# A change to a kernel

A Trainium2 kernel in raw Bass. Each change is traced through the code before it is run; then its result is given, and at the end why.

## The inputs

From the reference program:

~~~python
kernel_name = 'mk_rec_standalone_d1_rec_r8_c638b6'
~~~

The reference program's inputs, by name, type and shape:

~~~text
r_idx: int32 [2048, 26]
L0_rec_fm_emb: float32 [26, 12500, 16]
L0_rec_dnn_emb: float32 [26, 12500, 16]
L0_rec_lin_w: float32 [26, 12500]
L0_rec_fm_bias: float32 []
L0_rec_W1: float32 [416, 64]
L0_rec_b1: float32 [64]
L0_rec_W2: float32 [64, 32]
L0_rec_b2: float32 [32]
L0_rec_W3: float32 [32, 1]
L0_rec_b3: float32 [1]
L0_rec_Wf: float32 [2, 1]
L0_rec_bf: float32 [1]
~~~

## The kernel

This version passes the check below. Parts that the changes do not touch are left out, as marked.

~~~python
from contextlib import ExitStack
import concourse.bass as bass
from concourse import mybir
P = 128
F32 = mybir.dt.float32
BF16 = mybir.dt.bfloat16
I32 = mybir.dt.int32
U32 = mybir.dt.uint32
U8 = mybir.dt.uint8
ALU = mybir.AluOpType
ACT = mybir.ActivationFunctionType
AX = mybir.AxisListType
def deepfm_kernel(nc, r_idx, rows_dram, fm_bias, W1, b1, W2, b2, W3, b3, Wf, bf, out, V, DIRECT):
    B, F = r_idx.shape
    ROW = rows_dram.shape[1]
    D1, D2 = W2.shape
    E = W1.shape[0] // F
    TILES = B // P
    S = F - DIRECT
    DNN, FM, FM_LIN = slice(0, E), slice(E, 2 * E), slice(E, ROW)
    TERMS = E + 2
    WIDE = D1 + TERMS
    assert ROW == 2 * E + 1
    HT = 2
    NH = TILES // HT
    NG = NH // 2
    SPAN = HT * P
    HCELLS = S * HT
    CELLS = 2 * HCELLS
    TOP = 8
    SLOTS = 3 * TOP
    NS = NG * SLOTS
    COLS = 45
    GSTEP = COLS // NG
    GCOLS = GSTEP + 1
    PACE = 90
    WIN = 6
    REACH = 23
    VALUE_BITS = 14
    KEY = 1 << VALUE_BITS
    HALF_BITS = VALUE_BITS // 2
    HALF = 1 << HALF_BITS
    VALUES = 4
    FIELD_BITS = 5
    FIRST = 2
    assert V < KEY and CELLS * KEY < 1 << 24 and TILES % (2 * HT) == 0 and HT * P <= 256
    assert S <= 1 << FIELD_BITS and NH << FIELD_BITS <= 256 and NG * GSTEP + 1 == COLS
    assert FIRST + COLS <= SPAN and B * S + COLS * P < 1 << 24
    def low(c, h):
        return min(max((16 * c - PACE * h) // 4 - 1, 0), S - WIN)
    VISITS = [(c, h) for c in range(COLS) for h in range(NH)
              if c >= -(-PACE * h // 16) - 1 and 16 * c - PACE * h <= 4 * REACH]
    NV = len(VISITS)
    SLOT_OF = [VISITS.index((c, h)) for c in range(COLS) for h in [min(h for d, h in VISITS if d == c)]]
    LOWS = sorted({low(c, h) for c, h in VISITS})
    assert all(GSTEP * (h // 2) <= c < GSTEP * (h // 2) + GCOLS for c, h in VISITS)
    X_ROWS = TERMS + WIN * E
    LAND, X_DNN, X_FM = slice(0, ROW), slice(0, E), slice(E, 2 * E)
    X_SQ, X_SPREAD = ROW, slice(ROW + 1, ROW + 1 + WIN * E)
    TURN = slice(E, E + X_ROWS)
    SLOT = E + X_ROWS
    AT, DIR, DIR_TERMS = slice(0, S), slice(32, 32 + DIRECT * E), slice(32 + DIRECT * E, 32 + DIRECT * E + TERMS)
    DIR_SQ = DIR_TERMS.stop - 1
    D_ROWS = DIR_TERMS.stop
    assert S <= 32 and DIR_TERMS.start % 32 == 0 and D1 % 32 == 0 and D_ROWS <= P and X_ROWS <= P
    LAST_LAND = slice(D1 - E, D1 + E + 1)
    SINGLE_TILE = TILES - 2
    SINGLES = [(SINGLE_TILE, i) for i in range(3)]
    assert (1 + F * V) * ROW < 1 << 24
    BATCH = 32
    BY_ACT = 32
    PAIR = 2
    PIECES = [(HT * h, HT) for h in range(NH - 1)] + [(TILES - 2, 1), (TILES - 1, 1)]
    PARTS = PIECES
    EARLY = 4
    PAUSES = {19: [8, 9], 29: [10, 11], 39: [12, 13], COLS - 1: [14]}
    assert sum(PAUSES.values(), []) == list(range(HT * EARLY, TILES - 1))
    FETCHES, UNITS, waiting = [], [], []
    for d in range(EARLY):
        FETCHES += [("direct", t, i) for t in range(HT * d, HT * d + HT) for i in range(DIRECT)]
        UNITS += [("direct", d, [])]
    for c in range(COLS):
        FETCHES += [("column", c, 0)]
        waiting += [v for v in range(NV) if VISITS[v][0] == c]
        while len(waiting) >= PAIR or waiting and c == COLS - 1:
            UNITS += [("visits", 0, waiting[:PAIR])]
            waiting = waiting[PAIR:]
        for t in PAUSES.get(c, []):
            FETCHES += [("direct", t, i) for i in range(DIRECT)]
            UNITS += [("direct", d, []) for d, (first, n) in enumerate(PIECES) if first + n - 1 == t]
    FETCHES += [("direct", TILES - 1, i) for i in range(DIRECT)]
    FETCHES = [(kind, n, i) for kind, n, i in FETCHES if (n, i) not in SINGLES or kind == "column"]
    UNITS += [("direct", len(PIECES) - 1, []), ("field", TILES - 1, [])]
    N = len(UNITS)
    halves_of = [[PIECES[n][0] // HT] if kind == "direct" else [n // HT] if kind == "field" else
                 [VISITS[v][1] for v in vs] for kind, n, vs in UNITS]
    visit_units = [k for k in range(N) if UNITS[k][0] == "visits"]
    OPENS = [min(k for k in range(N) if h in halves_of[k]) for h in range(NH)]
    CLOSES = [max(k for k in range(N) if h in halves_of[k]) for h in range(NH)]
    LEFT_AT = 11
    LATE = 4
    FINAL = []
    for h in range(NH - 1):
        FINAL += [max([CLOSES[h]] + [k + 2 for k in FINAL[-1:]] + [LEFT_AT + 1])]
    FINAL += [N - 3, N - 1]
    assert sorted(set(FINAL)) == FINAL and UNITS[N - 3][1] == len(PIECES) - 2
    assert all(k + 3 <= N - 3 for k in FINAL[:-2])
    assert all(FINAL[h] < OPENS[h + 4] for h in range(NH - 4)) and OPENS[LATE] > LEFT_AT + 1
    AHEAD = 4
    with ExitStack() as ctx:
        def sb(name, shape, dt=F32):
            return ctx.enter_context(nc.sbuf_tensor(name, shape, dt))
        def bank(name):
            return ctx.enter_context(nc.psum_tensor(name, [P, 512], F32))
        def sem(name):
            return ctx.enter_context(nc.semaphore(name))
        ident = sb("ident", [P, P])
        direct_base = sb("direct_base", [P, DIRECT])
        key_base = sb("key_base", [P, CELLS])
        half_16 = sb("half_16", [P, NH])
        field_16 = sb("field_16", [P, S * HT])
        barrier_16 = sb("barrier_16", [P, NH, S, HT], U32)
        barrier_i = sb("barrier_i", [P, NH, S, HT], U32)
        barrier = sb("barrier", [P, NH, S, HT])
        sample_table = sb("sample_table", [P, SPAN])
        group_low = sb("group_low", [P, NG])
        group_32 = sb("group_32", [P, NG])
        own_no = sb("own_no", [P, 1], U32)
        later = sb("later", [P, P], BF16)
        ones_b = sb("ones_b", [P, P], BF16)
        ones = sb("ones", [P, 1])
        zero_row = sb("zero_row", [P, WIDE])
        w1_rows = sb("w1_rows", [S, E, D1])
        last_prod = sb("last_prod", [S, D1, E])
        last_squares = sb("last_squares", [S, E])
        w1_direct = sb("w1_direct", [D_ROWS, WIDE])
        w1_win = sb("w1_win", [X_ROWS, len(LOWS), WIDE])
        w2 = sb("w2", [D1, D2])
        w3 = sb("w3", [D2, 1])
        b1c = sb("b1c", [D1, 1])
        b2c = sb("b2c", [D2, 1])
        scal = sb("scal", [P, 5])
        fm_bias_c, b3_c, bf_c, wf0_c, wf1_c = (scal[:, i:i + 1] for i in range(5))
        const_c = sb("const_c", [P, 2])
        out_weights = sb("out_weights", [D2 + TERMS, 1])
        fm_ends = sb("fm_ends", [P, 2])
        fm_scale = sb("fm_scale", [P, 2])
        fm_shift = sb("fm_shift", [P, 2])
        idx_first = sb("idx_first", [P, HT, DIRECT], I32)
        idx = sb("idx", [P, TILES, F], I32)
        direct_wrap = sb("direct_wrap", [P, TILES, DIRECT])
        direct_value = sb("direct_value", [P, TILES, DIRECT])
        direct_row = sb("direct_row", [P, TILES, DIRECT], U32)
        single_word = sb("single_word", [P, len(SINGLES)], U32)
        single_byte = sb("single_byte", [P, len(SINGLES)], U32)
        single_at = sb("single_at", [1, len(SINGLES) * P], U32)
        capped = sb("capped", [P, NH, S, HT])
        value = sb("value", [P, NH, S, HT])
        own = sb("own", [P, NG, CELLS])
        pooled = sb("pooled", [P, NG, CELLS], BF16)
        own_count = sb("own_count", [P, NG])
        keys = sb("keys", [P, NG, CELLS])
        places = sb("places", [P, NG, CELLS])
        so_far = sb("so_far", [P, NG, CELLS])
        rests = [sb(f"rests{i}", [P, NG, CELLS]) for i in range(2)]
        top_key = sb("top_key", [P, NG, SLOTS])
        top_place = sb("top_place", [P, NG, SLOTS])
        place_i = sb("place_i", [P, NS], U32)
        slot_i = sb("slot_i", [P, NS], U32)
        col_i = sb("col_i", [P, NS], U32)
        key_i = sb("key_i", [P, NS], U32)
        cell_i = sb("cell_i", [P, NS], U32)
        local_i = sb("local_i", [P, NS], U32)
        field_i = sb("field_i", [P, NS], U32)
        tile_i = sb("tile_i", [P, NS], U32)
        second = sb("second", [P, NS])
        half_low = sb("half_low", [P, NS])
        half_field = sb("half_field", [P, NS])
        carried = sb("carried", [P, NS, VALUES], U32)
        lowest = sb("lowest", [P, NS])
        low_of = sb("low_of", [P, NS])
        beside = sb("beside", [P, NS])
        above = sb("above", [P, NS])
        within = sb("within", [P, NS])
        col_reached = sb("col_reached", [P, NS])
        col_of = sb("col_of", [P, NS])
        in_cols = sb("in_cols", [P, NS])
        to_slot = sb("to_slot", [P, NS, P], BF16)
        moved = sb("moved", [P, NS, VALUES * GCOLS], BF16)
        own_total = sb("own_total", [P, 1])
        placed_total = sb("placed_total", [P, 1])
        left_over = sb("left_over", [P, 1])
        left_i = sb("left_i", [1, 1], I32)
        got = sb("got", [P, NG, VALUES, GCOLS])
        got_place = sb("got_place", [P, COLS], U32)
        got_value = sb("got_value", [P, COLS])
        got_field_i = sb("got_field_i", [P, COLS], U32)
        got_half_i = sb("got_half_i", [P, COLS], U32)
        got_field = sb("got_field", [P, COLS])
        pool_row = sb("pool_row", [P, COLS], U32)
        sample = sb("sample", [P, COLS])
        pool = sb("pool", [P, NV, SLOT])
        squares = [sb(f"squares{i}", [P, PAIR, E]) for i in range(2)]
        to_sample = sb("to_sample", [P, AHEAD, PAIR, SPAN])
        direct = sb("direct", [P, TILES, DIRECT, ROW])
        last_field = sb("last_field", [P, ROW + 1])
        last_field_squares = sb("last_field_squares", [P, E])
        w1_field = sb("w1_field", [ROW + 1, WIDE])
        direct_wide = sb("direct_wide", [P, TILES, D_ROWS])
        direct_squares = sb("direct_squares", [P, HT, DIRECT, E])
        x = [sb(f"x{i}", [P, PAIR * SPAN]) for i in range(2)]
        field_no = sb("field_no", [P, S, HT])
        half_no = sb("half_no", [P, NG, CELLS])
        left_place = sb("left_place", [P, NG, CELLS], U32)
        left_col = sb("left_col", [P, NG, CELLS], U32)
        left_a = sb("left_a", [P, NG, CELLS])
# ... lines 217 to 222 left out
        LEFT_TILES = 2
# ... lines 224 to 232 left out
        sums_banks = [bank(f"sums{g}") for g in range(4)]
        xt = [bank(f"xt{i}") for i in range(2)]
        end_bank = bank("end_bank")
        tables = bank("tables")
        sample_no = tables[:, 0:SPAN]
        last_dnn = tables[0:S, SPAN:SPAN + E]
        field_is = [tables[:, SPAN + E + i * PAIR * WIN:SPAN + E + (i + 1) * PAIR * WIN].rearrange(
            "p (c w) -> p c w", w=WIN) for i in range(AHEAD)]
        after_ps, total_ps, temp_ps, to_col_ps = sums_banks
        left_ps = after_ps
        moved_banks = [*xt, end_bank, temp_ps]
        temp = temp_ps[:, 0:NG * CELLS].rearrange("p (g k) -> p g k", k=CELLS)
        temp_cells = temp_ps[:, 0:NG * CELLS].rearrange("p (h f q) -> p h f q", h=NH, q=HT)
# ... lines 246 to 248 left out
        def sums(h, rows, t, n):
            first = h // 4 * SPAN + t % HT * P
            return sums_banks[h % 4][rows, first:first + n * P]
        first_loaded = sem("first_loaded")
        idx_loaded = sem("idx_loaded")
# ... lines 254 to 292 left out
        sample_made = sem("sample_made")
# ... lines 294 to 297 left out
        turned = sem("turned")
        x_kept = sem("x_kept")
        first_done = sem("first_done")
        h1_kept = sem("h1_kept")
# ... lines 302 to 307 left out
        def fields_of(d):
            return DIRECT - (d == len(PIECES) - 1)
        row_bytes = rows_dram.rearrange("n r -> (n r)").unsqueeze(0).bitcast(U8)
        def fetch_singles(engine, start, stop):
            numbers = [engine.alloc_register(f"number{b}") for b in range(BATCH)]
            for j, (t, i) in enumerate(SINGLES):
                engine.wait_ge(single_made[j], 16)
                for first in range(start, stop, BATCH):
                    engine.load(numbers, single_at[:, j * P + first:j * P + first + BATCH])
                    for b in range(BATCH):
                        byte = bass.RuntimeValue.of_register_unchecked(numbers[b], min_val=0, max_val=4 * F * V * ROW)
                        engine.dma_start(direct[first + b:first + b + 1, t, i, :].bitcast(U8),
                                         row_bytes[:, bass.ds(byte, 4 * ROW)]).then_inc(single_landed[j], 16)
        def await_direct(engine, t, fields):
            singles = [j for j, (tile, i) in enumerate(SINGLES) if tile == t]
            engine.wait_ge(direct_landed[t], 16 * (fields - len(singles)))
            for j in singles:
                engine.wait_ge(single_landed[j], 16 * P)
        block = ctx.enter_context(nc.Block(no_gpsimd_drain=True))
        @block.sync
        def _(sp):
# ... lines 329 to 341 left out
            fetch_singles(sp, 0, P - BY_ACT)
            sp.wait_ge(y_kept, len(PARTS))
            sp.dma_start(out.rearrange("(p t) -> p t", p=P), y[:]).then_inc(stored, 16)
            sp.wait_ge(stored, 16)
        @block.gpsimd
        def _(gp):
# ... lines 348 to 368 left out
            def fetch(rows, numbers, semaphore):
                nc.gpsimd.indirect_dma_start(out=rows, out_offset=None, in_=rows_dram,
                                             in_offset=bass.IndirectOffsetOnAxis(ap=numbers, axis=0)
                                             ).then_inc(semaphore, 16)
            for kind, n, i in FETCHES:
                if kind == "direct":
                    if i == 0 and n in (0, HT):
                        gp.wait_ge(direct_made, 1 if n < HT else 2)
                    if (n, i) == (TILES - 1, DIRECT - 1):
# ... lines 378 to 380 left out
                else:
                    if n % GSTEP == 0 and n // GSTEP < NG:
                        gp.wait_ge(pool_made, n // GSTEP + 1)
                    fetch(pool[:, SLOT_OF[n], LAND], pool_row[:, n:n + 1], pool_landed[n])
# ... lines 385 to 400 left out
        def _(dve):
            steps = [0]
            def step(ins):
                ins.then_inc(step_done, 1)
                steps[0] += 1
            def settle():
                dve.wait_ge(step_done, steps[0])
            left_steps = [0]
            def left_step(ins):
                ins.then_inc(left_stepped, 1)
                left_steps[0] += 1
            def left_settle():
                dve.wait_ge(left_stepped, left_steps[0])
            def make_direct(ts, numbers):
                step(nc.vector.tensor_scalar(direct_wrap[:, ts], numbers, 0.0, float(V), ALU.is_lt, ALU.mult))
                settle()
                step(nc.vector.scalar_tensor_tensor(out=direct_value[:, ts], in0=numbers, scalar=float(V - 1),
                                                    in1=direct_wrap[:, ts], op0=ALU.min, op1=ALU.add))
                settle()
                n = ts.stop - ts.start
                nc.vector.scalar_tensor_tensor(
                    out=direct_row[:, ts], in0=direct_value[:, ts], scalar=0.0,
                    in1=direct_base[:].unsqueeze(1).broadcast_to([P, n, DIRECT]),
                    op0=ALU.max, op1=ALU.add).then_inc(direct_made, 1)
            def by_cell(t):
                return t[:].rearrange("p (g d) f q -> p g (d f q)", d=2)
            def by_group(t):
                return t[:].rearrange("p (g s) -> p g s", g=NG)
            def over_groups(table):
                return table.unsqueeze(1).broadcast_to([P, NG, CELLS])
            def over_halves(table):
                return table[:].rearrange("p f q -> p (f q)").unsqueeze(1).broadcast_to([P, NH, HCELLS])
            def by_half(t):
                return t[:].rearrange("p g (d k) -> p (g d) k", d=2)
# ... lines 435 to 450 left out
            nc.vector.memset(zero_row[:], 0.0).then_inc(zero_row_made, 1)
            nc.vector.memset(ones_b[:], 1.0)
            nc.vector.memset(direct_wide[:, TILES - 1, DIR.stop - E:DIR.stop], 0.0)
            nc.vector.memset(ones[:], 1.0)
# ... lines 455 to 525 left out
            settle()
            step(nc.vector.tensor_scalar(second[:], cell_i[:], float(HCELLS), None, ALU.is_ge))
            settle()
            step(nc.vector.scalar_tensor_tensor(out=local_i[:], in0=second[:], scalar=float(-HCELLS), in1=cell_i[:],
                                                op0=ALU.mult, op1=ALU.add))
            step(nc.vector.scalar_tensor_tensor(out=by_group(half_low), in0=by_group(second), scalar=-PACE / 4,
                                                in1=group_low[:].unsqueeze(2).broadcast_to([P, NG, SLOTS]),
                                                op0=ALU.mult, op1=ALU.add))
            step(nc.vector.scalar_tensor_tensor(out=by_group(half_field), in0=by_group(second),
                                                scalar=float(1 << FIELD_BITS),
                                                in1=group_32[:].unsqueeze(2).broadcast_to([P, NG, SLOTS]),
# ... lines 537 to 568 left out
            def make_moves(g):
# ... lines 570 to 573 left out
                step(nc.vector.tensor_tensor(to_col, col_of[:, mine].unsqueeze(2).broadcast_to([P, SLOTS, GCOLS]),
                                             numbers.unsqueeze(1).broadcast_to([P, SLOTS, GCOLS]), ALU.is_equal))
                nc.vector.tensor_tensor(to_slot[:, mine, :], slot_i[:, mine].unsqueeze(2).broadcast_to([P, SLOTS, P]),
                                        sample_no[:, 0:P].unsqueeze(1).broadcast_to([P, SLOTS, P]), ALU.is_equal
                                        ).then_inc(moves_made, 1)
# ... lines 579 to 667 left out
                    dve.wait_ge(left_w1_loaded, 16 * (f + 1))
                    left_step(nc.vector.tensor_tensor(left_squares[:], left_in[:, :, FM], left_in[:, :, FM], ALU.mult))
                    left_step(nc.vector.tensor_tensor(left_wide[:, :, D1:D1 + E + 1], left_wide[:, :, D1:D1 + E + 1],
                                                      left_in[:, :, FM_LIN], ALU.add))
                    left_settle()
                    left_step(nc.vector.tensor_reduce(left_square[:], left_squares[:], AX.X, ALU.add))
                    left_settle()
                    left_step(nc.vector.tensor_tensor(left_wide[:, :, WIDE - 1], left_wide[:, :, WIDE - 1],
                                                      left_square[:], ALU.add))
                    for t in range(0, TILES, LEFT_TILES):
                        ts = slice(t, t + LEFT_TILES)
                        left_step(nc.vector.tensor_tensor(
                            left_prod[:],
                            left_w1[:].rearrange("p e n -> p n e").unsqueeze(1).broadcast_to([P, LEFT_TILES, D1, E]),
                            left_in[:, ts, DNN].unsqueeze(2).broadcast_to([P, LEFT_TILES, D1, E]), ALU.mult))
                        left_settle()
                        left_step(nc.vector.tensor_reduce(left_first[:], left_prod[:], AX.X, ALU.add))
                        left_settle()
                        left_step(nc.vector.tensor_tensor(left_wide[:, ts, 0:D1], left_wide[:, ts, 0:D1], left_first[:],
                                                          ALU.add))
                        left_settle()
                    dve.sem_inc(left_added, 1)
            def make_ends():
                dve.wait_ge(small_loaded, 16 * 8)
                terms = slice(D1, D1 + TERMS)
                linear, square = ident[terms, WIDE - 2:WIDE - 1], ident[terms, WIDE - 1:WIDE]
                step(nc.vector.tensor_scalar(const_c[:, 0:1], b3_c, wf1_c, bf_c, ALU.mult, ALU.add))
                step(nc.vector.tensor_tensor(fm_ends[terms, 0:1], linear, square, ALU.add))
                step(nc.vector.scalar_tensor_tensor(out=fm_ends[terms, 1:2], in0=square, scalar=-0.5, in1=linear,
                                                    op0=ALU.mult, op1=ALU.add))
                step(nc.vector.tensor_tensor(out_weights[0:D2, :], w3[:], wf1_c[0:D2], ALU.mult))
                settle()
                step(nc.vector.tensor_scalar(fm_scale[terms, 0:1], fm_ends[terms, 0:1], -0.5, 0.5, ALU.mult, ALU.add))
                nc.vector.tensor_scalar(const_c[:, 1:2], fm_bias_c, wf0_c, const_c[:, 0:1], ALU.mult, ALU.add
                                        ).then_inc(const_made, 1)
                settle()
                step(nc.vector.tensor_tensor(fm_scale[terms, 1:2], fm_scale[terms, 0:1], wf0_c[terms], ALU.mult))
                step(nc.vector.tensor_tensor(fm_shift[terms, 0:1], fm_ends[terms, 1:2], wf0_c[terms], ALU.mult))
                settle()
            def match_samples(m):
                visits = UNITS[visit_units[m]][2]
                if m >= AHEAD:
                    dve.wait_ge(turned, visit_units[m - AHEAD] + 1)
                for j, v in enumerate(visits):
                    c, h = VISITS[v]
                    step(nc.vector.tensor_scalar(field_is[m % AHEAD][:, j, :], sample_no[:, 0:WIN], float(low(c, h)),
                                                 got_field[:, c:c + 1], ALU.add, ALU.is_equal))
                    ins = nc.vector.tensor_scalar(to_sample[:, m % AHEAD, j, :], sample_no, float(SPAN * h),
                                                  sample[:, c:c + 1], ALU.add, ALU.is_equal)
                ins.then_inc(sample_made, 1)
            def spread_fields(m):
                visits = UNITS[visit_units[m]][2]
                n, slots = len(visits), slice(visits[0], visits[-1] + 1)
                if m >= 2:
                    dve.wait_ge(squares_made, m - 1)
                for v in visits:
                    c, h = VISITS[v]
                    dve.wait_ge(pool_landed[c], 16)
                    if SLOT_OF[c] != v:
                        step(nc.vector.tensor_copy(pool[:, v, LAND], pool[:, v - 1, LAND]))
                settle()
                nc.vector.tensor_tensor(pool[:, slots, X_SPREAD].rearrange("p c (w e) -> p c w e", e=E),
                                        field_is[m % AHEAD][:, 0:n, :].unsqueeze(3).broadcast_to([P, n, WIN, E]),
                                        pool[:, slots, X_DNN].unsqueeze(2).broadcast_to([P, n, WIN, E]), ALU.mult
                                        ).then_inc(spread_made, 1)
                step(nc.vector.tensor_tensor(squares[m % 2][:, 0:n], pool[:, slots, X_FM], pool[:, slots, X_FM], ALU.mult))
                settle()
                nc.vector.tensor_reduce(pool[:, slots, X_SQ], squares[m % 2][:, 0:n], AX.X, ALU.add
                                        ).then_inc(squares_made, 1)
            def sum_direct(d):
                t, n = PIECES[d]
                ts = slice(t, t + n)
                if d:
                    dve.wait_ge(direct_summed, d)
                w = fields_of(d)
                for i in range(n):
                    await_direct(dve, t + i, w)
                step(nc.vector.tensor_tensor(direct_squares[:, 0:n, 0:w], direct[:, ts, 0:w, FM], direct[:, ts, 0:w, FM],
                                             ALU.mult))
                step(nc.vector.tensor_reduce(direct_wide[:, ts, DIR_TERMS.start:DIR_SQ],
                                             direct[:, ts, 0:w, FM_LIN].rearrange("p t i e -> p t e i"), AX.X, ALU.add))
                settle()
                nc.vector.tensor_reduce(direct_wide[:, ts, DIR_SQ],
                                        direct_squares[:, 0:n, 0:w].rearrange("p t i e -> p t (i e)"),
                                        AX.X, ALU.add).then_inc(direct_summed, 1)
            def square_field():
                dve.wait_ge(last_field_landed, 16)
                step(nc.vector.tensor_tensor(last_field_squares[:], last_field[:, FM], last_field[:, FM], ALU.mult))
                settle()
                nc.vector.tensor_reduce(last_field[:, ROW:ROW + 1], last_field_squares[:], AX.X, ALU.add
                                        ).then_inc(last_field_squared, 1)
            def end_fm(part):
                t, n = PARTS[part]
                h, at, terms = t // HT, slice(t * P, (t + n) * P), slice(D1, D1 + TERMS)
                dve.wait_ge(first_done, FINAL[part] + 1)
                step(nc.vector.tensor_scalar(fm_line[terms, at], sums(h, terms, t, n), fm_scale[terms, 1:2],
                                             fm_shift[terms, 0:1], ALU.mult, ALU.add))
                settle()
                nc.vector.tensor_tensor(ends[D2:D2 + TERMS, at], fm_line[terms, at], sums(h, terms, t, n), ALU.mult
                                        ).then_inc(fm_kept, 1)
            def unit(k):
                kind, n, visits = UNITS[k]
                if kind == "direct":
                    sum_direct(n)
                else:
                    m = visit_units.index(k)
                    spread_fields(m)
                    if m + 2 < len(visit_units):
                        match_samples(m + 2)
            for k in range(N - 2):
                if k == EARLY:
                    match_samples(0)
                    match_samples(1)
                unit(k)
                if k == EARLY + 2:
                    make_ends()
                if k == LEFT_AT:
                    dve.wait_ge(left_zeroed, 1)
                    left = dve.value_load(left_i[0:1, 0:1], min_val=0, max_val=B * S)
                    with dve.If(left > 0):
                        add_left()
                    dve.sem_inc(left_ready, 1)
                if k - 2 in FINAL:
                    end_fm(FINAL.index(k - 2))
            end_fm(len(PARTS) - 2)
            unit(N - 2)
            square_field()
            end_fm(len(PARTS) - 1)
        @block.tensor
        def _(pe):
            pe.wait_ge(ones_made, 1)
            pe.wait_ge(later_made, 2)
            pe.wait_ge(pooled_made, 1)
            cells = pooled[:].rearrange("p g k -> p (g k)")
            nc.tensor.matmul(after_ps[:, 0:NG * CELLS], lhsT=later[:], rhs=cells, start=True, stop=True
                             ).then_inc(counted, 1)
            nc.tensor.matmul(total_ps[:, 0:NG * CELLS], lhsT=ones_b[:], rhs=cells, start=True, stop=True
                             ).then_inc(counted, 1)
            pe.wait_ge(left_made, 1)
            nc.tensor.matmul(left_ps[0:1, 0:1], lhsT=left_over[:], rhs=ones[:], start=True, stop=True
                             ).then_inc(left_summed, 1)
            for g in range(NG):
                pe.wait_ge(moves_made, 2 * (g + 1))
                for s in range(SLOTS):
                    last = nc.tensor.matmul(moved_banks[g][:, 0:VALUES * GCOLS], lhsT=to_slot[:, g * SLOTS + s, :],
                                            rhs=moved[:, g * SLOTS + s, :], start=s == 0, stop=s == SLOTS - 1)
                last.then_inc(moved_over, 1)
            pe.wait_ge(got_kept, NG)
            pe.wait_ge(ident_made, 2)
            pe.wait_ge(weights_made, 2)
            pe.wait_ge(w1_loaded, 16 * (1 + len(LOWS)))
            all_rows = slice(0, WIDE)
            def turn(k):
                kind, n, visits = UNITS[k]
                if k >= 2:
                    pe.wait_ge(x_kept, k - 1)
                if kind == "direct":
                    t, tiles = PIECES[n]
                    pe.wait_ge(direct_put, n + 1)
                    pe.wait_ge(direct_summed, n + 1)
                    for j in range(tiles):
                        last = nc.tensor.matmul(xt[k % 2][0:D_ROWS, j * P:(j + 1) * P], lhsT=direct_wide[:, t + j, :],
                                                rhs=ident[:], start=True, stop=True)
                elif kind == "field":
                    pe.wait_ge(last_field_squared, 1)
                    last = nc.tensor.matmul(xt[k % 2][0:ROW + 1, 0:P], lhsT=last_field[:], rhs=ident[:],
                                            start=True, stop=True)
                else:
                    m = visit_units.index(k)
                    pe.wait_ge(spread_made, m + 1)
                    pe.wait_ge(squares_made, m + 1)
                    pe.wait_ge(sample_made, m + 1)
                    for j, v in enumerate(visits):
                        last = nc.tensor.matmul(xt[k % 2][0:X_ROWS, j * SPAN:(j + 1) * SPAN], lhsT=pool[:, v, TURN],
                                                rhs=to_sample[:, m % AHEAD, j, :], start=True, stop=True)
                last.then_inc(turned, 1)
            def ready(k, h):
                if h >= 4 and k == OPENS[h]:
                    pe.wait_ge(h1_kept, h - 3)
                    pe.wait_ge(fm_kept, h - 3)
            def add_left(h, stop):
                pe.wait_ge(left_ready, 1)
                for t in range(HT * h, HT * (h + 1)):
                    closing = stop and t == HT * (h + 1) - 1
                    last = nc.tensor.matmul(sums(h, all_rows, t, 1), lhsT=left_wide[:, t, :], rhs=ident[:],
                                            start=False, stop=closing)
                return last
            def first(k):
                kind, n, visits = UNITS[k]
                pe.wait_ge(x_kept, k + 1)
                if kind == "direct":
                    t, tiles = PIECES[n]
                    h = t // HT
                    ready(k, h)
                    if n == len(PIECES) - 1:
                        pe.wait_ge(h1_kept, len(PARTS) - 1)
                        pe.wait_ge(fm_kept, len(PARTS) - 1)
                    last = nc.tensor.matmul(sums(h, all_rows, t, tiles), lhsT=w1_direct[:],
                                            rhs=x[k % 2][0:D_ROWS, 0:tiles * P], start=k == OPENS[h],
                                            stop=h >= LATE and (n == NH - 1 or n < NH - 1 and k == CLOSES[h]),
                                            skip_group_check=n == len(PIECES) - 1)
                    if k == OPENS[h] and h >= LATE:
                        last = add_left(h, False)
                elif kind == "field":
                    pe.wait_ge(w1_field_loaded, 32)
                    last = nc.tensor.matmul(sums(n // HT, all_rows, n, 1), lhsT=w1_field[:], rhs=x[k % 2][0:ROW + 1, 0:P],
                                            start=False, stop=True, skip_group_check=True)
                else:
                    for j, v in enumerate(visits):
                        c, h = VISITS[v]
                        opening = k == OPENS[h] and h not in halves_of[k][:j]
                        if opening:
                            ready(k, h)
                        last = nc.tensor.matmul(sums(h, all_rows, HT * h, HT), lhsT=w1_win[:, LOWS.index(low(c, h)), :],
                                                rhs=x[k % 2][0:X_ROWS, j * SPAN:(j + 1) * SPAN], start=opening,
                                                stop=LATE <= h < NH - 1 and k == CLOSES[h] and h not in halves_of[k][j + 1:])
                        if opening and h >= LATE:
                            last = add_left(h, False)
                if k in FINAL[:LATE]:
                    last = add_left(FINAL.index(k), True)
                last.then_inc(first_done, 1)
            def second(part):
                t, n = PARTS[part]
                pe.wait_ge(h1_kept, part + 1)
                if part:
                    pe.wait_ge(y_kept, part)
                nc.tensor.matmul(h2_ps[:, 0:n * P], lhsT=w2[:], rhs=h1[:, t * P:(t + n) * P], start=True, stop=True
                                 ).then_inc(h2_done, 1)
            def third(part):
                t, n = PARTS[part]
                pe.wait_ge(fm_kept, part + 1)
                pe.wait_ge(h2_kept, part + 1)
                for i in range(t, t + n):
                    last = nc.tensor.matmul(logit_ps[:, i:i + 1], lhsT=ends[:, i * P:(i + 1) * P], rhs=out_weights[:],
                                            start=True, stop=True)
                last.then_inc(logit_done, 1)
            def stay_busy(n):
                for _ in range(n):
                    nc.tensor.matmul(tables[:], lhsT=ones_b[:], rhs=to_slot[:, 0:512 // P, :].rearrange("p s c -> p (s c)"),
                                     start=True, stop=True)
            for k in range(N - 2):
                turn(k)
                if k:
                    first(k - 1)
                if k - 2 in FINAL:
                    second(FINAL.index(k - 2))
                if k - 3 in FINAL:
                    third(FINAL.index(k - 3))
            first(N - 3)
            stay_busy(1)
            second(len(PARTS) - 2)
            stay_busy(1)
            third(len(PARTS) - 2)
            stay_busy(2)
            turn(N - 2)
            stay_busy(1)
            turn(N - 1)
            first(N - 2)
            first(N - 1)
            stay_busy(1)
            second(len(PARTS) - 1)
            stay_busy(1)
            third(len(PARTS) - 1)
        @block.scalar
        def _(act):
            nc.scalar.preload_act_table(ACT.Sigmoid)
            act.dma_start(w2[:], W2).then_inc(small_loaded, 16)
            act.dma_start(w3[:], W3).then_inc(small_loaded, 16)
            act.dma_start(b1c[:], b1.unsqueeze(1)).then_inc(small_loaded, 16)
            act.dma_start(b2c[:], b2.unsqueeze(1)).then_inc(small_loaded, 16)
            act.dma_start(fm_bias_c, fm_bias.unsqueeze(0).broadcast_to([P, 1])).then_inc(small_loaded, 16)
            act.dma_start(b3_c, b3.unsqueeze(0).broadcast_to([P, 1])).then_inc(small_loaded, 16)
            act.dma_start(bf_c, bf.unsqueeze(0).broadcast_to([P, 1])).then_inc(small_loaded, 16)
            act.dma_start(scal[:, 3:5], Wf.rearrange("a b -> b a").broadcast_to([P, 2])).then_inc(small_loaded, 16)
            act.wait_ge(zero_row_made, 1)
            nc.scalar.copy(left_wide[:], zero_row[:].unsqueeze(1).broadcast_to([P, TILES, WIDE])).then_inc(left_zeroed, 1)
            act.wait_ge(zeros_made, 1)
            for i, f in enumerate(LOWS):
                act.dma_start(w1_win[TERMS:X_ROWS, i, 0:D1], W1[f * E:(f + WIN) * E, :]).then_inc(w1_loaded, 16)
            fetch_singles(act, P - BY_ACT, P)
            act.wait_ge(small_loaded, 16 * 8)
            def keep(k):
                kind, n, visits = UNITS[k]
                if kind == "direct":
                    t, tiles = PIECES[n]
                    w = fields_of(n)
                    for j in range(tiles):
                        await_direct(act, t + j, w)
                    nc.scalar.copy(direct_wide[:, t:t + tiles, DIR.start:DIR.start + w * E].rearrange(
                        "p t (i e) -> p t i e", e=E), direct[:, t:t + tiles, 0:w, DNN]).then_inc(direct_put, 1)
                    rows, width = D_ROWS, tiles * P
                elif kind == "field":
                    rows, width = ROW + 1, P
                else:
                    rows, width = X_ROWS, PAIR * SPAN
                act.wait_ge(turned, k + 1)
                if k >= 2:
                    act.wait_ge(first_done, k - 1)
                nc.scalar.copy(x[k % 2][0:rows, 0:width], xt[k % 2][0:rows, 0:width]).then_inc(x_kept, 1)
            def end_first(part):
                t, n = PARTS[part]
                act.wait_ge(first_done, FINAL[part] + 1)
                nc.scalar.activation(h1[:, t * P:(t + n) * P], sums(t // HT, slice(0, D1), t, n), ACT.Relu,
                                     bias=b1c[:, 0:1]).then_inc(h1_kept, 1)
            def end_second(part):
                t, n = PARTS[part]
                act.wait_ge(h2_done, part + 1)
                nc.scalar.activation(ends[0:D2, t * P:(t + n) * P], h2_ps[:, 0:n * P], ACT.Relu, bias=b2c[:, 0:1]
                                     ).then_inc(h2_kept, 1)
            def end_third(part):
                t, n = PARTS[part]
                act.wait_ge(logit_done, part + 1)
                if part == 0:
                    act.wait_ge(const_made, 1)
                nc.scalar.activation(y[:, t:t + n], logit_ps[:, t:t + n], ACT.Sigmoid, bias=const_c[:, 1:2]
                                     ).then_inc(y_kept, 1)
            for k in range(N - 2):
                keep(k)
                if k - 1 in FINAL:
                    end_first(FINAL.index(k - 1))
                if k - 2 in FINAL:
                    end_second(FINAL.index(k - 2))
                if k - 3 in FINAL:
                    end_third(FINAL.index(k - 3))
            end_first(len(PARTS) - 2)
            end_second(len(PARTS) - 2)
            end_third(len(PARTS) - 2)
            keep(N - 2)
            keep(N - 1)
            end_first(len(PARTS) - 1)
            end_second(len(PARTS) - 1)
            end_third(len(PARTS) - 1)
DIRECT_FIELDS = (1, 20, 21, 22)
_NAMES = ["r_idx", "rows", "fm_bias", "W1", "b1", "W2", "b2", "W3", "b3", "Wf", "bf"]
def kernel(**inputs):
    import numpy as np
    import concourse.bacc as bacc
    from concourse.bass_utils import run_bass_kernel_spmd
    given = {n: np.asarray(inputs[n if n == "r_idx" else "L0_rec_" + n]) for n in _NAMES if n != "rows"}
    dnn_emb, fm_emb, lin_w = (np.asarray(inputs["L0_rec_" + n]) for n in ("dnn_emb", "fm_emb", "lin_w"))
    F, V, E = dnn_emb.shape
    order = [f for f in range(F) if f not in DIRECT_FIELDS] + list(DIRECT_FIELDS)
    dnn_emb, fm_emb, lin_w = dnn_emb[order], fm_emb[order], lin_w[order]
    given["r_idx"] = given["r_idx"][:, order]
    given["W1"] = given["W1"].reshape(F, E, -1)[order].reshape(F * E, -1)
    rows = np.zeros((1 + F * V, 2 * E + 1), dnn_emb.dtype)
    rows[1:] = np.concatenate([dnn_emb, fm_emb, lin_w[:, :, None]], axis=2).reshape(F * V, 2 * E + 1)
    given["rows"] = rows
    given["fm_bias"] = given["fm_bias"].reshape(1)
    nc = bacc.Bacc("TRN2", target_bir_lowering=False, num_devices=1)
    arrays, args = {}, []
    for name in _NAMES:
        a = np.ascontiguousarray(given[name])
        arrays[f"in_{name}"] = a
        args.append(nc.dram_tensor(f"in_{name}", a.shape, mybir.dt.from_np(a.dtype), kind="ExternalInput").ap())
    B = given["r_idx"].shape[0]
    args.append(nc.dram_tensor("out", (B,), F32, kind="ExternalOutput").ap())
    deepfm_kernel(nc, *args, V, len(DIRECT_FIELDS))
    r = run_bass_kernel_spmd(nc, [arrays], core_ids=[0])
    return r.results[0]["out"]
~~~

## The check

Each version is built for the chip and then run in the instruction-level simulator with its race detector on. The run must end, and the outputs must be finite and agree with the reference within bounds. A version can fail by a data race, a semaphore race, a deadlock, NaN or inf, wrong values, a read of memory that it has not written, or a refusal by the build. The simulator fills memory that was never written with NaN and refuses most reads of bytes that still belong to an earlier tile.

## Change 1, to the kernel above

~~~diff
--- before.py
+++ after.py
@@ -104,7 +104,10 @@
         FINAL += [max([CLOSES[h]] + [k + 2 for k in FINAL[-1:]] + [LEFT_AT + 1])]
     FINAL += [N - 3, N - 1]
     assert sorted(set(FINAL)) == FINAL and UNITS[N - 3][1] == len(PIECES) - 2
-    assert all(k + 3 <= N - 3 for k in FINAL[:-2])
+    NEAR = N - 6
+    BEYOND = len(PARTS) - 3
+    assert FINAL[BEYOND] == NEAR - 1 and all(k + 3 < NEAR for k in FINAL[:BEYOND])
+    assert all(UNITS[k][0] == "visits" for k in range(NEAR, NEAR + 3))
     assert all(FINAL[h] < OPENS[h + 4] for h in range(NH - 4)) and OPENS[LATE] > LEFT_AT + 1
     AHEAD = 4
     with ExitStack() as ctx:
@@ -774,7 +777,7 @@
                     spread_fields(m)
                     if m + 2 < len(visit_units):
                         match_samples(m + 2)
-            for k in range(N - 2):
+            for k in range(NEAR):
                 if k == EARLY:
                     match_samples(0)
                     match_samples(1)
@@ -789,6 +792,11 @@
                     dve.sem_inc(left_ready, 1)
                 if k - 2 in FINAL:
                     end_fm(FINAL.index(k - 2))
+            unit(NEAR)
+            end_fm(BEYOND)
+            unit(NEAR + 1)
+            unit(NEAR + 2)
+            unit(N - 3)
             end_fm(len(PARTS) - 2)
             unit(N - 2)
             square_field()
@@ -905,7 +913,7 @@
                 for _ in range(n):
                     nc.tensor.matmul(tables[:], lhsT=ones_b[:], rhs=to_slot[:, 0:512 // P, :].rearrange("p s c -> p (s c)"),
                                      start=True, stop=True)
-            for k in range(N - 2):
+            for k in range(NEAR):
                 turn(k)
                 if k:
                     first(k - 1)
@@ -913,6 +921,19 @@
                     second(FINAL.index(k - 2))
                 if k - 3 in FINAL:
                     third(FINAL.index(k - 3))
+            first(NEAR - 1)
+            stay_busy(2)
+            turn(NEAR)
+            second(BEYOND)
+            first(NEAR)
+            third(BEYOND)
+            stay_busy(1)
+            turn(NEAR + 1)
+            turn(NEAR + 2)
+            first(NEAR + 1)
+            first(NEAR + 2)
+            turn(N - 3)
+            stay_busy(1)
             first(N - 3)
             stay_busy(1)
             second(len(PARTS) - 2)
@@ -921,8 +942,9 @@
             stay_busy(2)
             turn(N - 2)
             stay_busy(1)
+            first(N - 2)
             turn(N - 1)
-            first(N - 2)
+            stay_busy(1)
             first(N - 1)
             stay_busy(1)
             second(len(PARTS) - 1)
@@ -981,7 +1003,7 @@
                     act.wait_ge(const_made, 1)
                 nc.scalar.activation(y[:, t:t + n], logit_ps[:, t:t + n], ACT.Sigmoid, bias=const_c[:, 1:2]
                                      ).then_inc(y_kept, 1)
-            for k in range(N - 2):
+            for k in range(NEAR):
                 keep(k)
                 if k - 1 in FINAL:
                     end_first(FINAL.index(k - 1))
@@ -989,6 +1011,13 @@
                     end_second(FINAL.index(k - 2))
                 if k - 3 in FINAL:
                     end_third(FINAL.index(k - 3))
+            end_first(BEYOND)
+            keep(NEAR)
+            end_second(BEYOND)
+            end_third(BEYOND)
+            keep(NEAR + 1)
+            keep(NEAR + 2)
+            keep(N - 3)
             end_first(len(PARTS) - 2)
             end_second(len(PARTS) - 2)
             end_third(len(PARTS) - 2)
~~~

### Trace

1. The hunks in order.
- Head: an assert is replaced by `NEAR = N - 6`, `BEYOND = len(PARTS) - 3` and two asserts.
- Vector loop: stops at `NEAR`. The tail is unrolled as `unit(NEAR)`, `end_fm(BEYOND)`, `unit(NEAR + 1)`, `unit(NEAR + 2)`, `unit(N - 3)`. It touches `first_done`, `fm_kept`, `spread_made`, `sample_made`, `pool` and `field_is`.
- Tensor loop: stops at `NEAR`. The tail has reordered `turn`, `first`, `second`, `third` and new `stay_busy` calls. It touches `xt`, the sums banks, `tables`, `turned` and `first_done`.
- Tensor end: `first(N - 2)` moves ahead of `turn(N - 1)`, and `stay_busy(1)` is put between `turn(N - 1)` and `first(N - 1)`.
- Scalar loop: stops at `NEAR`. The tail is unrolled with `keep`, `end_first`, `end_second` and `end_third`, touching `x`, `x_kept`, `h1_kept`, `h2_kept` and `y_kept`.

2. Numbers for the asserts. `sum(PAUSES.values(), []) == list(range(HT * EARLY, TILES - 1))` gives 8..14, so TILES = 16, NH = 8, NG = 4, SPAN = 256.
- `VISITS` per half: h0 columns 0..5, h1 5..11, h2 11..17, h3 16..22, h4 22..28, h5 28..33, h6 33..39, h7 39..44. NV = 53.
- `UNITS`: 0..3 direct, 4..15 visits, 16 direct 4, 17..22 visits, 23 direct 5, 24..29 visits, 30 direct 6, 31 visits (48,49), 32 visits (50,51), 33 visit (52), 34 direct 7, 35 direct 8, 36 field. N = 37.
- `CLOSES` for h = 0..6: 6, 10, 14, 18, 21, 25, 30. `FINAL` = [12, 14, 16, 18, 21, 25, 30, 34, 36].
- NEAR = 31 and BEYOND = 9 - 3 = 6. `FINAL[6]` = 30 = NEAR - 1; the largest earlier one gives 25 + 3 = 28 < 31; units 31, 32, 33 are visits. All the new asserts hold.

3. Does the shortened loop drop a part? The loops run k = 0..30. `k - 2 in FINAL` and `k - 3 in FINAL` reach 25 at k = 27 and 28, so parts 0..5 are handled inside. Part 6 is done by the explicit `BEYOND` calls. `LEFT_AT` = 11 and `EARLY + 2` = 6 are below 31. Nothing is lost or doubled.

4. Could the new order deadlock? Tensor order after the loop: first 30, busy, turn 31, second 6, first 31, third 6, busy, turn 32, turn 33, first 32, first 33, turn 34, busy, first 34.
- `first(30)` needs x_kept 31, from `keep(30)` in the loop.
- Scalar `end_first(6)` waits `first_done` 31, met by first 30. `keep(31)` waits turned 32 and first_done 30.
- `second(6)` waits h1_kept 7 and y_kept 6. `third(6)` waits fm_kept 7, from `end_fm(6)` after `unit(31)`, and h2_kept 7, from `end_second(6)`.
- `end_third(6)` waits logit_done 7 before `keep(32)`, and third 6 is issued before turn 32.
- `turn(33)` waits x_kept 32, which is `keep(31)`. `keep(33)` waits first_done 32, which is first 31. `keep(34)` waits first_done 33 and turned 35; first 32 precedes turn 34.
- End: `first(35)` waits x_kept 36, and `keep(35)` needs turned 36, issued before it. `turn(36)` waits x_kept 35. `keep(36)` waits first_done 35, met.
No cycle appears. Increment order of `turned` and `first_done` stays by unit number.

5. The `xt` and `x` halves. turn 33 overwrites `xt[1]` after x_kept 32 (unit 31 copied out). `keep(33)` overwrites `x[1]` after first_done 32 (first 31 finished reading). turn 34 overwrites `xt[0]` after x_kept 33. These are guarded by the same waits `pe.wait_ge(x_kept, k - 1)` and `act.wait_ge(first_done, k - 1)`.

6. What does the moved `stay_busy` write? Its matmul is
`nc.tensor.matmul(tables[:], lhsT=ones_b[:], rhs=to_slot[...]..., start=True, stop=True)`.
That is all 128 partitions and all 512 columns of the bank `tables`. The same bank holds `sample_no = tables[:, 0:SPAN]`, and `field_is` for four buffers starting at column SPAN + E. So each `stay_busy` overwrites live tables unless the Vector engine has finished with them.

7. Was that finished in the earlier order? The first `stay_busy` stood after `first(34)`, past `turn(33)`, which waits `spread_made`, `squares_made` and `sample_made` for the last visit unit. Every read of `field_is` and `sample_no` was therefore behind those waits.

8. Is it finished at the new `stay_busy(2)` after `first(30)`? The waits already passed by the tensor queue reach only unit 30: x_kept 31, direct_summed 7, and the spread_made/sample_made counts of unit 29. With M visit units, index M-4 is unit 29 and M-3, M-2, M-1 are units 31, 32, 33. `stay_busy` itself contains no wait.
Vector work after `sum_direct(6)` in unit 30:
- `unit(31)` runs `spread_fields(M-3)`, reading `field_is[m % AHEAD]` in the bank, then `match_samples(M-1)`, reading `sample_no` and writing `field_is`.
- `match_samples(M-1)` waits only `turned` ≥ visit_units[M-5] + 1 = 29, and `spread_fields` waits `squares_made` and `pool_landed`. None of them involves the busy matmuls.
So the tensor write of `tables` and the Vector accesses of the same columns have no order in either direction.

9. Might an indirect chain order them? Tensor to Vector: `turned` for unit 31 comes after the busy matmuls, but the Vector engine does not need it for unit 31; `first_done` 31 precedes them and is awaited only in `end_fm(6)`, after unit 31. Vector to tensor: unit 31's `spread_made` and `sample_made` are waited in `turn(31)`, after the busy matmuls. The chain does not exist. The Trainium skill's page on PSUM says TensorE writing and VectorE reading or writing one bank and quadrant together is a collision that hardware neither arbitrates nor stalls, so the overlap is a genuine fault.

10. The values would suffer as well. Units 31..33 have their `field_is` filled up to two visit units ahead (M-3 and M-2 before unit 31 starts). The busy result, column counts of `to_slot`, replaces these flags, and replaces `sample_no` before unit 33's match. This is finite data and depends on timing for part of it; it comes behind the unordered access.

11. Remaining busy calls. `stay_busy(1)` after `third(6)` follows fm_kept 7, so unit 31 including the match for unit 33 is finished, but `spread_fields` of units 32 and 33 still reads `field_is` unordered: the same fault again. The one after `turn(34)` follows `turn(33)`'s waits on the last visit unit, so it is clear, as are all later ones. The lines left out (`add_left`, make_moves and others) lie before these points and cannot add a wait inside the printed tensor block.

12. Weighing: the asserts hold, no deadlock and no lost part. The certain fault is `stay_busy(2)` placed before `turn(31)`, a full-bank write of `tables` with nothing ordering it against the Vector engine's `field_is` and `sample_no` accesses in unit 31. Corrupted flags are the consequence behind it. The forecast is that the race detector reports a data race on the PSUM bank `tables`.

Verdict before the run: it fails with a data race (chance of passing: 3 in 100).

### Result

The version failed with a data race.

~~~text
PsumBankConflict: PSUM bank conflict (core 0): PE WRITE(tables) and the earlier DVE READ(tables) both use PSUM bank 7, partitions 0-31, and nothing orders them: the earlier instruction is DVE instruction #387 and engine PE is only synchronized with DVE instructions through #382.
Prior Instruction I-3775 : DVE TensorScalarPtr out=[dt.float32@to_sample_set+1024:[[2048, 128], [1, 256]]] in=[dt.float32@tables_set:[[512, 128], [1, 256]], 1792, dt.float32@sample_set+44:[[45, 128], [1, 1]]] op0=AluOpType.add reverse0=False op1=AluOpType.is_equal reverse1=False apply_transpose=False is_tensor_scalar_addr=False is_scalar_tensor_tensor=False is_tensor_tensor_scan=False negate_second_output=False  update:S[sample_made]++1
Current Instruction I-4271 :  PE Matmult out=[dt.float32@tables_set:[[512, 128], [1, 512]]] in=[dt.bfloat16@to_slot_set:[[12288, 128], [1, 512]], dt.bfloat16@ones_b_set:[[128, 128], [1, 128]]] start_tensor_calc=True stop_tensor_calc=True tile_size=(128, 128) tile_position=(0, 0) 
~~~

## Trying a fix

Step 8 found this fault, and step 11 its second place. DVE #387 writes `to_sample` at +1024 with `sample` column 44 and 1792 = 7 * 256: `match_samples(26)` in `unit(31)`. PE is ordered only through #382, unit 30's last reduction. The early busy calls need another bank.

~~~diff
--- before.py
+++ after.py
@@ -910,7 +910,7 @@
                                             start=True, stop=True)
                 last.then_inc(logit_done, 1)
-            def stay_busy(n):
+            def stay_busy(n, into=tables):
                 for _ in range(n):
-                    nc.tensor.matmul(tables[:], lhsT=ones_b[:], rhs=to_slot[:, 0:512 // P, :].rearrange("p s c -> p (s c)"),
+                    nc.tensor.matmul(into[:], lhsT=ones_b[:], rhs=to_slot[:, 0:512 // P, :].rearrange("p s c -> p (s c)"),
                                      start=True, stop=True)
             for k in range(NEAR):
@@ -923,10 +923,10 @@
                     third(FINAL.index(k - 3))
             first(NEAR - 1)
-            stay_busy(2)
+            stay_busy(2, xt[NEAR % 2])
             turn(NEAR)
             second(BEYOND)
             first(NEAR)
             third(BEYOND)
-            stay_busy(1)
+            stay_busy(1, xt[(NEAR + 1) % 2])
             turn(NEAR + 1)
             turn(NEAR + 2)
~~~

`first(30)` has waited for `x_kept` 31, so both `xt` banks are copied out. The busy results are then replaced by the next `turn` in the same queue before `turned` lets ACT read. The later busy calls keep `tables`, behind the waits of `turn(33)`. No count or space changes. The remaining risk is an alias in the left-out lines or another fault in the reordered tail, which the recounted waits make unlikely. Chance of passing: 91 in 100.

The patched version passed the check.

The run confirms that no race is left in the check; the patched version was not run on a chip. The patch cures the fault: filler results land in an `xt` bank that ACT has already copied out and that the next `turn` overwrites. It adds no wait and gives up no part of the change. No other place needs mending. The run does not prove the second redirected call alone, since the failing run stopped before it.

## Why change 1 failed

The deciding rule is in the message: two engines used one PSUM bank with nothing ordering them. The Trainium skill's PSUM page says such an overlap raises `PSUM_COLLISION` and corrupts reads, and later `field_is` reads would also find overwritten flags, so a chip is exposed (not run). Before the change, the waits of `turn(33)` for the last visit unit stood in front of every `stay_busy`.

The trace in hindsight. One link in step 9 is misplaced. The `sample_made` that Vector raises inside `unit(31)` comes from `match_samples(26)`; it is the 27th and is awaited in `turn(33)`, while `turn(31)` awaits only the 25th, raised earlier. Both waits stand after the first busy matmuls, so no chain exists either way. Step 8 decided it, and the result bears out step 9's claim that no indirect chain orders the two engines.

Step 11's second fault, the `stay_busy(1)` after `third(BEYOND)` against the `field_is` reads of units 32 and 33, was not reached by the failing run. The patched version does not have it, since that call now writes `xt`. Step 10's wrong values are likewise not run. Its statement that `sample_no` is replaced before unit 33's match depends on timing and did not hold in the failing run: the message names that match's read as the earlier of the two accesses.

To carry over. When filler matmuls that overwrite a whole PSUM bank are moved earlier, list every other tensor in that bank. Check that each access to them by Vector or Scalar is ordered either before the filler or after it, and that the filler overwrites no value that is still to be read.
